# A change to a kernel

A Trainium2 kernel in raw Bass. Each change is traced through the code before it is run; then its result is given, and at the end why.

## The inputs

The reference program's inputs, by name, type and shape:

~~~text
x: float32 [8, 64, 512]
ctx_768: float32 [8, 1601, 384]
L0_xattn_Wq: float32 [512, 512]
L0_xattn_bq: float32 [512]
L0_xattn_Wk: float32 [384, 512]
L0_xattn_bk: float32 [512]
L0_xattn_Wv: float32 [384, 512]
L0_xattn_bv: float32 [512]
L0_xattn_Wo: float32 [512, 512]
L0_xattn_bo: float32 [512]
L0_attn_Wq: float32 [512, 512]
L0_attn_Wkv: float32 [512, 128]
L0_attn_Wk: float32 [128, 512]
L0_attn_Wv: float32 [128, 0]
L0_attn_Wo: float32 [512, 512]
L0_attn_q_g: float32 [32]
L0_attn_k_g: float32 [32]
L0_ffn_router_w: float32 [512, 8]
L0_ffn_router_b: float32 [8]
L0_ffn_w1: float32 [8, 512, 2048]
L0_ffn_b1: float32 [8, 2048]
L0_ffn_w2: float32 [8, 2048, 512]
L0_ffn_b2: float32 [8, 512]
~~~

## The kernel

This version passes the check below. Parts that the changes do not touch are left out, as marked.

~~~python
from contextlib import ExitStack
import concourse.bass as bass
from concourse import mybir
ALU = mybir.AluOpType
ACT = mybir.ActivationFunctionType
AX = mybir.AxisListType
F32 = mybir.dt.float32
F32R = mybir.dt.float32r
U32 = mybir.dt.uint32
I32 = mybir.dt.int32
P = 128
BANK = 512
LN_EPS = 1e-5
def kernel_body(nc, x, ctx_t, wq, bq_t, wk, bk_t, wv, bv_t, wo, bo, router_w, router_b,
                                w1, b1_t, w2, b2, out):
    B, NQ, D = x.shape
    DC, NK = ctx_t.shape[1:]
    T = B * NQ
    TT = T // P
    KD = D // P
    KC = DC // P
    HEADS, HD = 16, D // 16
# ... lines 23 to 26 left out
    E, _, HID = w1.shape
# ... lines 28 to 30 left out
    CHUNKS = len(CHUNK_TILES)
# ... lines 32 to 38 left out
    HALF = P // 2
# ... lines 40 to 48 left out
    HG = HID // (4 * P)
    HT = HID // P
# ... lines 51 to 57 stand in the diff
    BT = len(ROWS)
    MOST = -(-T // BLOCK)
    assert TT == D // P
    MAX_BLOCKS = (TOP_K * T + E * (BLOCK - 1)) // BLOCK + 1
    TABLE = MAX_BLOCKS + 1
    GROUP = 16
    ENDS = 3
# ... lines 65 to 67 left out
    xn_dram = nc.dram_tensor("xn_scratch", (T, D), F32, kind="Internal").ap()
    out_flat = out.rearrange("b q d -> (b q) d")
    x_rows = x.rearrange("b q d -> (b q) d").rearrange("(t p) d -> p t d", p=P)
    out_rows = out.rearrange("b q d -> (b q) d").rearrange("(t p) d -> p t d", p=P)
    ctx_view = ctx_t.rearrange("b (c p) n -> b p c n", p=P)
    with ExitStack() as stack:
        def sb(name, shape, dt, where=stack):
            return where.enter_context(nc.sbuf_tensor(name, shape, dt))
        def sem(name):
            return stack.enter_context(nc.semaphore(name))
        ps = stack.enter_context(nc.psum_tensor("ps", [P, 8, BANK], F32))
# ... lines 79 to 167 left out
        sel = place("sel", [P, TT, BLOCK], F32R, moe)
        xg_raw = place("xg_raw", [P, BT, D], F32, moe)
        xg_mix = place("xg_mix", [P, KD, 2, BLOCK], F32R, moe)
        pad_to(LOW, "moe_pad", moe)
        acc = place("acc", [P, TT, D], F32, moe)
# ... lines 173 to 180 left out
        y_gated = place("y_gated", [P, BT, D], F32, moe)
# ... lines 182 to 184 left out
        past = place("past", [P, TABLE, TABLE], F32, moe)
        past_n = place("past_n", [P, TABLE, TABLE], F32, moe)
# ... lines 187 to 194 left out
        before = place("before", [P, P], F32, moe)
        slot_no = place("slot_no", [P, BLOCK], F32, moe)
        b1_cur = sb("b1_cur", [P, 1, HT], F32, moe)
        token_no = sb("token_no", [P, TT], F32, moe)
        gates_e = sb("gates_e", [P, E, TT, 2], F32R, moe)
        who = sb("who", [P, 1, TT, 4], F32R, moe)
        from_end = sb("from_end", [P, TT], F32, moe)
        others = sb("others", [P, TT, E], F32, moe)
        idx_next = sb("idx_next", [P, BT], U32, moe)
        idx_cur = sb("idx_cur", [P, BT], U32, moe)
        gate_next = sb("gate_next", [P, BT], F32, moe)
        gate_cur = sb("gate_cur", [P, BT], F32, moe)
        key_raw = sb("key_raw", [P, 1, TT], F32, moe)
        key_wrap = sb("key_wrap", [P, 1, TT], F32, moe)
        key_cur = sb("key_cur", [P, 1, TT], F32, moe)
# ... lines 210 to 224 left out
        block_no = sb("block_no", [P, TABLE], F32, moe)
        count_sb = sb("count_sb", [P, E], F32, moe)
        rank_e = sb("rank_e", [P, E, TT], F32, moe)
# ... lines 228 to 233 left out
        base = sb("base", [P, TABLE], F32, moe)
        left = sb("left", [P, TABLE], F32, moe)
        left2 = sb("left2", [P, TABLE], F32, moe)
        order = sb("order", [P, TABLE], F32, moe)
        two_more = sb("two_more", [P, TABLE], F32, moe)
        owner_held = sb("owner_held", [P, TABLE], F32, moe)
        base_unordered = sb("base_unordered", [P, TABLE], F32, moe)
        limits = sb("limits", [P, ENDS], F32, moe)
        table_f = sb("table_f", [P, TABLE + ENDS], F32, moe)
        table = sb("table", [P, TABLE + ENDS], I32, moe)
# ... lines 244 to 277 left out
        gates_ready, gates_turned, gates_high, gates_split = sem("gates_ready"), sem("gates_turned"), sem("gates_high"), sem("gates_split")
# ... lines 279 to 285 stand in the diff
        b1_set, gate_set, key_set, sel_ready = sem("b1_set"), sem("gate_set"), sem("key_set"), sem("sel_ready")
        xg_high, xg_low = sem("xg_high"), sem("xg_low")
# ... lines 288 to 290 left out
        y_taken = [sem(f"y_taken{i}") for i in range(BT)]
# ... lines 292 to 302 left out
        PIECES = 2
# ... lines 304 to 324 left out
        HIDDEN_AHEAD = 2
# ... lines 326 to 333 stand in the diff
            return PIECES * (HG * b + group) + piece + 1
# ... lines 335 to 342 stand in the diff
            return pe.matmul(acc_ap, a_lo, b_hi, start=False, stop=stop)
        block = stack.enter_context(nc.Block())
        @block.sync
        def _(sp):
# ... lines 347 to 406 left out
            sp.dma_start(acc[:], x_rows).then_inc(x1_loaded, 16)
            sp.dma_start(bo_bc[:], bo.rearrange("(o n) -> o n", o=1).broadcast_to([P, D])).then_inc(bo_loaded, 16)
            sp.dma_start(rw_raw[:], router_w.rearrange("(k p) e -> p k e", p=P)).then_inc(small_loaded, 16)
            sp.dma_start(rb_bc[:], router_b.rearrange("(o n) -> o n", o=1).broadcast_to([P, E])).then_inc(small_loaded, 16)
# ... lines 411 to 414 left out
            def load_w1(e, g, slot):
                cols = slice(g * BANK, (g + 1) * BANK)
                src = w1_view[e, :, :, cols] if isinstance(e, int) else \
                    w1_view[bass.ds(e, 1), :, :, cols].rearrange("o p k h -> (o p) k h")
                sp.dma_start(w_raw[slot][:, 0], src).then_inc(w1_loaded[slot], 16)
            def load_w2(e, g, slot):
                src = w2_view[e, g] if isinstance(e, int) else \
                    w2_view[bass.ds(e, 1), g].rearrange("o p j d -> (o p) j d")
                sp.dma_start(w_raw[slot][:, 1], src).then_inc(w2_loaded[slot], 16)
            load_w1(0, 0, 0)
            load_w2(0, 0, 0)
            sp.wait_ge(pv_taken, B + 1)
            load_w1(0, 1, 1)
# ... lines 428 to 444 stand in the diff
            nc.gpsimd.memset(ident[:], 0.0).then_inc(zeroed, 1)
# ... lines 446 to 464 left out
            def split_ctx(job_plus_1, c, loaded, free=None):
# ... lines 466 to 473 left out
                nc.gpsimd.tensor_tensor(ctx_lo[slot][:, :, 0:n], ctx_raw[slot][:, :, 0:n],
                                        ctx_hi[slot][:, :, 0:n].bitcast(F32), ALU.subtract).then_inc(ctx_split, 1)
            def place_queries(b, g):
                for half in range(2):
                    for quad in range(HPG):
                        rows, cols = slice(HD * quad, HD * (quad + 1)), slice(NQ * (quad % 2), NQ * (quad % 2 + 1))
# ... lines 480 to 543 left out
            nc.gpsimd.tensor_tensor(b2_mix[CROSS_LANES, :], b2_sb[:], b2_mix[HIGH_LANES, :].bitcast(F32),
                                    ALU.subtract).then_inc(b2_split, 1)
# ... lines 546 to 551 left out
            nc.gpsimd.tensor_tensor(rw_lo[:], rw_raw[:], rw_hi[:].bitcast(F32), ALU.subtract).then_inc(rw_split, 1)
# ... lines 553 to 562 left out
            nc.gpsimd.iota(limits[:], pattern=[[GROUP, ENDS]], base=GROUP, channel_multiplier=0,
                           allow_small_or_imprecise_dtypes=True).then_inc(rows_cleared, 1)
            nc.gpsimd.memset(two_more[:], 2.0).then_inc(rows_cleared, 1)
            nc.gpsimd.memset(gate_next[:], 0.0).then_inc(rows_cleared, 1)
            nc.gpsimd.memset(idx_next[:].bitcast(F32), 0.0).then_inc(rows_cleared, 1)
            nc.gpsimd.memset(h_sum[:, :, P:BLOCK], 0.0).then_inc(rows_cleared, 1)
            pool.wait_ge(numbers_ready, 6)
# ... lines 570 to 613 stand in the diff
                nc.scalar.activation(warmed[:, i:i + 1], ones[:, 0:1], fn)
# ... lines 615 to 619 left out
            for i in range(2):
                ks = slice(i * KD // 2, (i + 1) * KD // 2)
                nc.scalar.copy(wq_hi[:, ks, :], wq_raw[:, ks, :]).then_inc(wq_high, 1)
# ... lines 623 to 627 left out
            def proj_high_part(unit, n, bank):
                kind, a, c = unit
                act.wait_ge(proj_ready, n + 1)
                if kind == "keys":
                    m = KEYS_EVEN[c]
                    for i in range(2):
                        rows = slice(i * HALF, (i + 1) * HALF)
# ... lines 635 to 673 left out
            def step(b, s, before, last=False):
                act.wait_ge(negmax_ready, STEPS * b + s + 1)
                w = KEY0[FULL]
                nc.scalar.activation(probs[:, 0:w].rearrange("p (c k) -> p c k", c=FULL),
                                     ps[:, SCORE_BANK:SCORE_BANK + FULL, 0:KEYS[0]], ACT.Exp,
                                     bias=negmax[:, 0:1], accum_out=rowsum[:, 0:1]).then_inc(exp_done, 1)
                nc.scalar.activation(probs[:, w:NK], ps[:, SCORE_BANK + FULL, 0:KEYS[FULL]], ACT.Exp,
                                     bias=negmax[:, 0:1], accum_out=rowsum[:, 1:2]).then_inc(exp_done, 1)
                has_job = not (last and s >= CHUNKS)
                if has_job:
                    job_high(b, s, range(EARLY))
                for c in range(CHUNKS):
                    act.wait_ge(pt_ready, CHUNKS * (STEPS * b + s) + c + 1)
                    n = CHUNK_TILES[c]
                    nc.scalar.copy(pt_mix[:, TILE0[c]:TILE0[c] + n, 0, :],
                                   ps[:, SCORE_BANK + c, 0:n * P].rearrange("p (t r) -> p t r", t=n)
                                   ).then_inc(pt_high, 1)
                if last and s == CHUNKS - 1:
                    act.wait_ge(scaled, B - 1)
                    context_high(slice(0, TILES_BEFORE * P))
                if has_job:
                    job_high(b, s, range(EARLY, UNITS[s % CHUNKS]))
                if last and s == CHUNKS:
                    act.wait_ge(wo_loaded, 16)
                    nc.scalar.copy(wo_hi[:], wo_raw[:]).then_inc(wo_high, 1)
# ... lines 699 to 714 left out
            def w1_high_piece(group, piece, b=0):
                slot = group % 2
                if piece == 0:
                    act.wait_ge(w1_loaded[slot], 16 * (HG // 2 * b + group // 2 + 1))
                nc.scalar.copy(w_hi[slot][:, 0, piece_of(piece), :], w_raw[slot][:, 0, piece_of(piece), :]
                               ).then_inc(w1_high, 1)
            def w2_high_piece(group, piece, b=0):
                slot = group % 2
                if piece == 0:
                    act.wait_ge(w2_loaded[slot], 16 * (HG // 2 * b + group // 2 + 1))
# ... lines 725 to 746 left out
            for lanes in (HIGH_LANES, CROSS_LANES):
# ... lines 748 to 758 stand in the diff
                                     bias=b1_cur[:, 0, c:c + 1]).then_inc(h_parted, 1)
# ... lines 760 to 762 left out
            def weight_high(b, c):
                g, i = c // 4, c % 4
                if i < 2:
# ... lines 766 to 810 stand in the diff
        @block.vector
        def _(dve):
            steps = [0]
            def step(ins):
                steps[0] += 1
                ins.then_inc(vector_step, 1)
                dve.wait_ge(vector_step, steps[0])
# ... lines 818 to 823 left out
            def normalised(src, dst, tiles, n):
# ... lines 825 to 831 left out
                for t in tiles:
                    nc.vector.tensor_scalar(dst[:, t, :], src[:, t, :], mv[:, t, 0:1], rstd[:, t:t + 1],
                                            ALU.subtract, ALU.mult).then_inc(xn_ready, 1)
# ... lines 835 to 865 left out
            def proj_low_part(unit, n, bank):
                kind, a, c = unit
                dve.wait_ge(proj_high, n + 1)
                if kind == "keys":
                    m = KEYS_EVEN[c]
                    cols = slice(KEY0[c], KEY0[c] + m)
                    for i in range(2):
                        rows, other = slice(i * HALF, (i + 1) * HALF), slice((1 - i) * HALF, (2 - i) * HALF)
# ... lines 874 to 1042 left out
            nc.vector.tensor_scalar(negtop[:], top[:, :, 0], -1.0, None, ALU.mult).then_inc(negtop_ready, 1)
# ... lines 1044 to 1053 left out
            nc.vector.scalar_tensor_tensor(out=others[:], in0=keep[:], scalar=1.0,
                                           in1=from_end[:].rearrange("p (t o) -> p t o", o=1).broadcast_to([P, TT, E]),
                                           op0=ALU.subtract, op1=ALU.mult).then_inc(vector_step, 1)
# ... lines 1057 to 1063 left out
            nc.vector.tensor_tensor(gates[:], egk[:], ginv[:].rearrange("p (t o) -> p t o", o=1).broadcast_to([P, TT, E]),
                                    ALU.mult).then_inc(gates_ready, 1)
            dve.wait_ge(gates_ready, 1)
            by_expert = gates[:].rearrange("p t e -> p e t")
            step(nc.vector.tensor_copy(gates_e[:, :, :, 0], by_expert))
            nc.vector.tensor_tensor(gates_e[:, :, :, 1], by_expert, gates_e[:, :, :, 0].bitcast(F32), ALU.subtract)
            dve.wait_ge(numbers_ready, 7)
# ... lines 1071 to 1081 stand in the diff
                dve.wait_ge(key_set, 3 * b + 2)
# ... lines 1083 to 1111 stand in the diff
            def sum_hidden(b, c, n):
                dve.wait_ge(h_parted, HT * b + c + 1)
                nc.vector.tensor_tensor(h_sum[:, c % 4, 0:n], ps[:, hidden_bank(c), 0:n], h_part[:, c % 2, 0:n],
                                        ALU.add).then_inc(h_summed, 1)
            def relu_low(b, c, n):
                dve.wait_ge(h_high, HT * b + c + 1)
                nc.vector.scalar_tensor_tensor(out=h_mix[:, c % 4, 1, 0:n], in0=h_sum[:, c % 4, 0:n], scalar=0.0,
                                               in1=h_mix[:, c % 4, 0, 0:n].bitcast(F32), op0=ALU.max,
                                               op1=ALU.subtract).then_inc(h_split, 1)
# ... lines 1121 to 1126 left out
            def sum_outputs(b, n):
                for m in range(KD):
                    dve.wait_ge(y_product, KD * b + m + 1)
                    nc.vector.tensor_reduce(yt[:, m, 0:n], ps[:, m, 0:2 * BLOCK].rearrange("p (i s) -> p s i", i=2)[:, 0:n, :],
                                            AX.X, ALU.add).then_inc(y_summed, 1)
            dve.wait_ge(rows_cleared, 5)
# ... lines 1133 to 1139 stand in the diff
                                    ALU.subtract).then_inc(gates_split, 1)
# ... lines 1141 to 1143 left out
            step(nc.vector.tensor_scalar(count_sb[:, 0:1], count_sb[:, 0:1], float(WIDE), 0.0, ALU.subtract, ALU.max))
            step(nc.vector.tensor_scalar(some[:], count, 0.0, None, ALU.is_gt))
# ... lines 1146 to 1152 left out
            by_block = lambda v: v.rearrange("p (b o) -> p b o", o=1)
            by_other = lambda v: v.rearrange("p (o e) -> p o e", o=1)
            experts_wide, blocks_wide = [P, TABLE, E], [P, TABLE, TABLE]
# ... lines 1156 to 1162 left out
            nc.vector.tensor_scalar(owner_held[:], owner[:], float(E - 1), None, ALU.min)
            nc.vector.tensor_scalar(left2[:], owner[:], 0.0, float(WIDE), ALU.is_equal, ALU.mult)
            step(nc.vector.tensor_tensor(is_past, by_block(owner[:]).broadcast_to(experts_wide),
                                         by_other(expert_no[:]).broadcast_to(experts_wide), ALU.is_equal))
            step(nc.vector.tensor_tensor(is_past_n, is_past, by_other(count).broadcast_to(experts_wide), ALU.mult))
            step(nc.vector.tensor_reduce(left[:], is_past_n, AX.X, ALU.add))
            nc.vector.scalar_tensor_tensor(out=base_unordered[:], in0=start2[:], scalar=float(BLOCK), in1=left2[:],
# ... lines 1170 to 1233 stand in the diff
        def _(pe):
# ... lines 1235 to 1249 left out
            def project(unit, n, bank):
                kind, a, c = unit
                for k in range(KC):
# ... lines 1253 to 1256 left out
                    else:
                        chunk = max(i for i in range(CHUNKS) if TILE0[i] <= a)
                        slot, r, w = chunk % 2, rows_of(a), D // 2
                        keys = slice((a - TILE0[chunk]) * P, (a - TILE0[chunk]) * P + r)
# ... lines 1261 to 1294 left out
            def output_projection(t, ks=range(KD)):
                pe.wait_ge(ot_early, GROUPS)
                for k in ks:
# ... lines 1298 to 1300 left out
                    rows = slice(t * P, (t + 1) * P)
# ... lines 1302 to 1305 left out
            def step(b, s, before, last_batch=False):
                g, n = s // 2, STEPS * b + s
                if s % 2 == 0:
                    pe.wait_ge(qbd_ready, GROUPS * b + g + 1)
                    pe.wait_ge(proj_split, key_units_done(b, g))
                for c in range(CHUNKS):
                    if before is not None:
                        pe.wait_ge(pt_split, CHUNKS * (n - 1) + c + 1)
                    m = KEYS_EVEN[c]
                    cols = slice(KEY0[c], KEY0[c] + m)
                    pe.matmul(ps[:, SCORE_BANK + c, 0:m], qbd_hi[:, s, :], k_mix[:, s, cols], start=True, stop=False)
                    pe.matmul(ps[:, SCORE_BANK + c, 0:m], qbd_lo[:, s, :], k_mix[:, s, cols], start=False,
                              stop=True).then_inc(scores_ready, 1)
                if before is not None:
                    context(*before)
                has_job = not (last_batch and s >= CHUNKS)
                if has_job:
                    run_job(b, s, range(EARLY))
                if last_batch and s >= STEPS - 2:
                    output_projection(s - (STEPS - 2), (2, 3))
                elif last_batch and s >= CHUNKS:
                    pe.wait_ge(proj_split, LAST_UNITS)
                    unread(6, 6, qbd_hi[:, s, :], k_mix[:, s, 0:BANK])
                for c in range(CHUNKS):
                    if c == 0 or c == FULL:
                        pe.wait_ge(exp_done, 2 * n + (1 if c == 0 else 2))
                    for i in range(CHUNK_TILES[c]):
                        r = rows_of(TILE0[c] + i)
                        key = KEY0[c] + i * P
                        last = pe.transpose(ps[0:r, SCORE_BANK + c, i * P:(i + 1) * P], probs[:, key:key + r], ident[:])
                    last.then_inc(pt_ready, 1)
                if last_batch and s == STEPS - 1:
                    output_projection(2, (0,))
                elif last_batch and s > CHUNKS:
                    output_projection(s - CHUNKS - 1, (0, 1))
                elif last_batch and s == CHUNKS:
                    unread(5, 6, qbd_hi[:, s, :], k_mix[:, s, 0:BANK])
                if has_job:
                    run_job(b, s, range(EARLY, UNITS[s % CHUNKS]))
# ... lines 1345 to 1401 left out
            pe.wait_ge(gates_ready, 1)
# ... lines 1403 to 1425 stand in the diff
                pe.matmul(both, hi, mix[:, :, 0:n], start=first, stop=False)
                return pe.matmul(high, lo, mix[:, 0, 0:n], start=False, stop=end)
            def hidden(b, c, n):
# ... lines 1429 to 1431 left out
                for k in range(KD):
                    if i == 0:
                        pe.wait_ge(w1_split, pieces_done(b, g, k // PIECE))
# ... lines 1435 to 1439 left out
            def outputs_by_rows(b, c):
                g, i = c // 4, c % 4
                pe.wait_ge(w2_split, pieces_done(b, g, i // PIECE))
                pe.wait_ge(h_split, HT * b + c + 1)
                if c == 0:
                    pe.wait_ge(y_summed, KD * b + KD)
                    pe.wait_ge(y_taken[0], y_taken_by(b))
# ... lines 1447 to 1450 left out
            def outputs(b, c, n):
                g, i = c // 4, c % 4
                pe.wait_ge(w2_split, pieces_done(b, g, i // PIECE))
                pe.wait_ge(h_split, HT * b + c + 1)
                for m in range(KD):
                    if c == 0:
                        pe.wait_ge(y_summed, KD * b + m + 1)
                        if m < BT:
                            pe.wait_ge(y_taken[m], y_taken_by(b))
                    cols = slice(m * P, (m + 1) * P)
                    last = doubled(m, w_hi[g % 2][:, 1, i, cols], w_lo[g % 2][:, 1, i, cols], h_mix[:, c % 4, :, :],
                                   c == 0, c == HT - 1, n)
# ... lines 1463 to 1469 stand in the diff
                        last = pe.transpose(ps[0:rows, u, m * P:(m + 1) * P], yt[:, m, u * P:u * P + rows], ident[:])
                    last.then_inc(y_turned, 1)
            pe.wait_ge(sel_ready, 1)
            for half in range(2):
                for k in range(2):
                    d = slice((2 * half + k) * P, (2 * half + k + 1) * P)
                    for t in range(TT):
                        last = pe.matmul(ps[:, 4 + half, k * BLOCK:k * BLOCK + WIDE], xn[:, t, d],
                                         sel[:, t, 0:WIDE].bitcast(F32),
# ... lines 1479 to 1482 left out
            for t in range(TT):
                pe.matmul(ps[:, t, :], gates_mix[:, t * P:(t + 1) * P], b2_mix[:], start=True,
# ... lines 1485 to 1503 stand in the diff
                        outputs_by_rows(b, c)
                hidden(b + 1, 0, ahead)
                if n > P:
                    turn_outputs(b, n)
                else:
# ... lines 1509 to 1516 stand in the diff
_INS = ["x", "ctx_t", "wq", "bq_t", "wk", "bk_t", "wv", "bv_t", "wo", "bo", "router_w", "router_b",
# ... lines 1518 to 1548 left out
~~~

## The check

Each version is built for the chip and then run in the instruction-level simulator with its race detector on. The run must end, and the outputs must be finite and agree with the reference within bounds. A version can fail by a data race, a semaphore race, a deadlock, NaN or inf, wrong values, a read of memory that it has not written, or a refusal by the build. The simulator fills memory that was never written with NaN and refuses most reads of bytes that still belong to an earlier tile.

## Change 1, to the kernel above

~~~diff
--- before.py
+++ after.py
@@ -51,7 +51,7 @@
     HIGH_LANES, CROSS_LANES, LOW_LANES = slice(0, E), slice(32, 32 + E), slice(64, 64 + E)
     LANES = 64 + E
     TOP_K = 2
-    REST = P // 4
+    REST = 3 * P // 4
     BLOCK = P + REST
     WIDE = P + P // 4
     ROWS = (P, REST)
@@ -279,7 +279,7 @@
         lanes_cleared, b2_high, b2_split, b2_product = sem("lanes_cleared"), sem("b2_high"), sem("b2_split"), sem("b2_product")
         counts_product, table_ready, keep_ready = sem("counts_product"), sem("table_ready"), sem("keep_ready")
         ranks_product = sem("ranks_product")
-        xn_stored, rows_moved = sem("xn_stored"), sem("rows_moved")
+        xn_stored, rows_moved = sem("xn_stored"), [sem(f"rows_moved{u}") for u in range(BT)]
         idx_product, idx_ready, xg_turned = sem("idx_product"), sem("idx_ready"), sem("xg_turned")
         rows_cleared = sem("rows_cleared")
         w1_high, w1_split, w2_high, w2_split = sem("w1_high"), sem("w1_split"), sem("w2_high"), sem("w2_split")
@@ -326,8 +326,8 @@
         FOUND = slice(480, 480 + 4 * BT)
         def rows_of(t):
             return P if t < KT - 1 else KLAST
-        def rows_moved_by(b):
-            return 64 * b + 64
+        def rows_moved_by(b, u):
+            return 32 * b + (48 if u == 0 else 16)
         def y_taken_by(b):
             return 1 + b
         def pieces_done(b, group, piece):
@@ -335,8 +335,11 @@
         def piece_of(piece):
             return slice(PIECE * piece, PIECE * (piece + 1))
         def ends_loaded(engine):
-            return [engine.value_load(table[0:1, TABLE + i:TABLE + i + 1], min_val=1, max_val=MAX_BLOCKS)
+            engine.wait_ge(table_ready, 1)
+            return [engine.value_load(table[0:1, TABLE + i:TABLE + i + 1], min_val=1 + i // 2, max_val=MAX_BLOCKS)
                     for i in range(ENDS)]
+        def parts(n):
+            return [(u, min(P, n - u * P)) for u in range(BT) if n > u * P]
         def three_pass(pe, acc_ap, a_hi, a_lo, b_hi, b_lo, start, stop):
             pe.matmul(acc_ap, a_hi, b_hi, start=start, stop=False)
             pe.matmul(acc_ap, a_hi, b_lo, start=False, stop=False)
@@ -428,17 +431,22 @@
             load_w2(0, 1, 1)
             sp.wait_ge(xn_ready, 2 * TT)
             sp.dma_start(xn_dram.rearrange("(t p) d -> p t d", p=P), xn[:]).then_inc(xn_stored, 16)
-            sp.wait_ge(table_ready, 1)
+            def refill(b, g, owner_next):
+                sp.wait_ge(w1_split, pieces_done(b, g, PIECES - 1))
+                load_w1(owner_next, (g + 2) % HG, g % 2)
+                sp.wait_ge(w2_split, pieces_done(b, g, PIECES - 1))
+                load_w2(owner_next, (g + 2) % HG, g % 2)
+            for g in range(HG - 2):
+                refill(0, g, 0)
             blocks = ends_loaded(sp)[2]
-            with sp.Fori(0, blocks) as b:
+            second = sp.value_load(table[0:1, 1:2], min_val=0, max_val=E - 1)
+            for g in range(HG - 2, HG):
+                refill(0, g, second)
+            with sp.Fori(1, blocks) as b:
                 expert = sp.value_load(table[0:1, bass.ds(b, 1)], min_val=0, max_val=E - 1)
                 expert_next = sp.value_load(table[0:1, bass.ds(b + 1, 1)], min_val=0, max_val=E - 1)
                 for g in range(HG):
-                    owner_next = expert if g + 2 < HG else expert_next
-                    sp.wait_ge(w1_split, pieces_done(b, g, PIECES - 1))
-                    load_w1(owner_next, (g + 2) % HG, g % 2)
-                    sp.wait_ge(w2_split, pieces_done(b, g, PIECES - 1))
-                    load_w2(owner_next, (g + 2) % HG, g % 2)
+                    refill(b, g, expert if g + 2 < HG else expert_next)
             sp.wait_ge(xn_stored, 16)
         @block.gpsimd
         def _(pool):
@@ -570,44 +578,51 @@
             for i in (0, 3):
                 last = nc.gpsimd.tensor_copy(who[:, 0, :, i], token_no[:])
             last.then_inc(numbers_ready, 1)
-            def gather_rows(b, moved):
+            def gather_rows(b, moved, n):
                 pool.wait_ge(xn_stored, 16)
                 pool.wait_ge(idx_ready, b + 1)
-                pool.reg_add(moved, moved, 32)
-                for u in range(BT):
-                    nc.gpsimd.indirect_dma_start(xg_raw[0:ROWS[u], u, :], None, xn_dram,
-                                                 bass.IndirectOffsetOnAxis(idx_next[0:ROWS[u], u:u + 1], 0),
-                                                 bounds_check=T - 1).then_inc(rows_moved, 16)
-            def add_rows(b, moved, all_moved):
+                for u, rows in parts(n):
+                    pool.reg_add(moved[u], moved[u], 16)
+                    nc.gpsimd.indirect_dma_start(xg_raw[0:rows, u, :], None, xn_dram,
+                                                 bass.IndirectOffsetOnAxis(idx_next[0:rows, u:u + 1], 0),
+                                                 bounds_check=T - 1).then_inc(rows_moved[u], 16)
+            def add_rows(b, moved, n):
                 pool.wait_ge(gate_set, b + 1)
-                pool.wait_ge(rows_moved, moved)
-                for u in range(BT):
+                for u, rows in parts(n):
+                    pool.wait_ge(rows_moved[u], moved[u])
                     pool.wait_ge(y_taken[u], y_taken_by(b + 1))
-                    if u == 0:
-                        pool.reg_add(all_moved, all_moved, 64)
-                    else:
-                        pool.reg_add(moved, moved, 32)
-                    nc.gpsimd.indirect_dma_start(out_flat, bass.IndirectOffsetOnAxis(idx_cur[0:ROWS[u], u:u + 1], 0),
-                                                 y_gated[0:ROWS[u], u, :], None, bounds_check=T - 1, compute_op=ALU.add).then_inc(rows_moved, 16)
+                    pool.reg_add(moved[u], moved[u], 16)
+                    nc.gpsimd.indirect_dma_start(out_flat, bass.IndirectOffsetOnAxis(idx_cur[0:rows, u:u + 1], 0),
+                                                 y_gated[0:rows, u, :], None, bounds_check=T - 1, compute_op=ALU.add).then_inc(rows_moved[u], 16)
             pool.wait_ge(xn_ready, 2 * TT)
-            nc.gpsimd.dma_start(out_rows, acc[:]).then_inc(rows_moved, 16)
+            nc.gpsimd.dma_start(out_rows, acc[:]).then_inc(rows_moved[0], 16)
             nc.gpsimd.memset(gates_mix[:].bitcast(F32), 0.0).then_inc(lanes_cleared, 1)
-            pool.wait_ge(rows_moved, 16)
+            pool.wait_ge(rows_moved[0], 16)
             pool.wait_ge(y_summed, TT)
-            nc.gpsimd.dma_start(out_rows, acc[:], accum_op=ALU.add).then_inc(rows_moved, 16)
-            pool.wait_ge(table_ready, 1)
-            blocks = ends_loaded(pool)[2]
-            moved, all_moved = pool.alloc_register("moved"), pool.alloc_register("all_moved")
-            pool.reg_mov(moved, 32)
-            pool.reg_mov(all_moved, 32)
-            with pool.Fori(0, blocks) as b:
+            nc.gpsimd.dma_start(out_rows, acc[:], accum_op=ALU.add).then_inc(rows_moved[0], 16)
+            moved = [pool.alloc_register(f"moved{u}") for u in range(BT)]
+            pool.reg_mov(moved[0], 32)
+            pool.reg_mov(moved[1], 0)
+            def block_rows(b, n, ahead):
                 pool.wait_ge(xg_turned, 2 * b + 2)
-                gather_rows(b + 1, moved)
-                add_rows(b, moved, all_moved)
+                gather_rows(b + 1, moved, ahead)
+                add_rows(b, moved, n)
+            large_end, wide_end, blocks = ends_loaded(pool)
+            block_rows(0, WIDE, BLOCK)
+            with pool.If(large_end > 1):
+                with pool.Fori(1, large_end) as b:
+                    block_rows(b, BLOCK, BLOCK)
+            with pool.If(wide_end > large_end):
+                with pool.Fori(large_end, wide_end) as b:
+                    block_rows(b, WIDE, WIDE)
+            with pool.If(blocks > wide_end):
+                with pool.Fori(wide_end, blocks) as b:
+                    block_rows(b, P, P)
             for i in range(2):
                 pool.wait_ge(w1_loaded[i], 16 * (HG // 2 * blocks + 1))
                 pool.wait_ge(w2_loaded[i], 16 * (HG // 2 * blocks + 1))
-            pool.wait_ge(rows_moved, all_moved)
+            for u in range(BT):
+                pool.wait_ge(rows_moved[u], moved[u])
         @block.scalar
         def _(act):
             def warm(fn, i):
@@ -748,11 +763,12 @@
                 nc.scalar.copy(gates_mix[lanes, :], ps[0:E, 3, :]).then_inc(gates_high, 1)
             for piece in range(PIECES):
                 w1_high_piece(1, piece)
-            def gathered_high(b):
+            def gathered_high(b, n):
                 for half in range(2):
                     act.wait_ge(xg_turned, 2 * b + half + 1)
-                    nc.scalar.copy(xg_mix[:, 2 * half:2 * half + 2, 0, :],
-                                   ps[:, 4 + half, 0:2 * BLOCK].rearrange("p (k s) -> p k s", k=2)).then_inc(xg_high, 1)
+                    nc.scalar.copy(xg_mix[:, 2 * half:2 * half + 2, 0, 0:n],
+                                   ps[:, 4 + half, 0:2 * BLOCK].rearrange("p (k s) -> p k s", k=2)[:, :, 0:n]
+                                   ).then_inc(xg_high, 1)
             def low_term(b, c, n):
                 act.wait_ge(h_ready, HT * b + c + 1)
                 nc.scalar.activation(h_part[:, c % 2, 0:n], ps[:, hidden_bank(c), BLOCK:BLOCK + n], ACT.Identity,
@@ -766,45 +782,54 @@
                     w1_high_piece(g + 1, i, b)
                 else:
                     w2_high_piece(g + 1, i - 2, b)
-            def gate_rows(b):
+            def gate_rows(b, n):
                 act.wait_ge(gate_set, b + 1)
-                act.wait_ge(rows_moved, rows_moved_by(b))
-                for u in range(BT):
+                for u, rows in parts(n):
+                    act.wait_ge(rows_moved[u], rows_moved_by(b, u))
                     act.wait_ge(y_turned, BT * b + u + 1)
-                    nc.scalar.activation(y_gated[0:ROWS[u], u, :], ps[0:ROWS[u], u, :], ACT.Identity,
-                                         scale=gate_cur[0:ROWS[u], u:u + 1]).then_inc(y_taken[u], 1)
+                    nc.scalar.activation(y_gated[0:rows, u, :], ps[0:rows, u, :], ACT.Identity,
+                                         scale=gate_cur[0:rows, u:u + 1]).then_inc(y_taken[u], 1)
+                if n <= P:
+                    act.sem_inc(y_taken[1], 1)
             def take_bias_product(t):
                 act.wait_ge(b2_product, t + 1)
                 nc.scalar.copy(acc[:, t, :], ps[:, t, :]).then_inc(y_summed, 1)
-            gathered_high(0)
-            act.wait_ge(rows_moved, 16)
+            gathered_high(0, WIDE)
+            act.wait_ge(rows_moved[0], 16)
             act.wait_ge(b1_set, 1)
             for c in range(HIDDEN_AHEAD):
                 take_bias_product(2 * c)
                 low_term(0, c, WIDE)
                 take_bias_product(2 * c + 1)
                 relu_high(0, c, WIDE)
-            def block_high(b, n, ahead):
+            def block_high(b, n, ahead, ends=None):
                 for c in range(HIDDEN_AHEAD, HT):
                     low_term(b, c, n)
                     if c == HT - 1:
                         relu_high(b, c, n)
-                        gathered_high(b + 1)
+                        gathered_high(b + 1, ahead)
                     weight_high(b, c)
                     if c < HT - 1:
                         relu_high(b, c, n)
+                    if ends is not None and c == 9:
+                        ends.extend(ends_loaded(act))
                 act.wait_ge(b1_set, b + 2)
                 low_term(b + 1, 0, ahead)
                 weight_high(b + 1, 0)
                 relu_high(b + 1, 0, ahead)
-                gate_rows(b)
+                gate_rows(b, n)
                 low_term(b + 1, 1, ahead)
                 weight_high(b + 1, 1)
                 relu_high(b + 1, 1, ahead)
-            act.wait_ge(table_ready, 1)
-            wide_end, large_end, blocks = ends_loaded(act)
-            with act.Fori(0, wide_end) as b:
-                block_high(b, WIDE, BLOCK)
+            ends = []
+            block_high(0, WIDE, BLOCK, ends)
+            large_end, wide_end, blocks = ends
+            with act.If(large_end > 1):
+                with act.Fori(1, large_end) as b:
+                    block_high(b, BLOCK, BLOCK)
+            with act.If(wide_end > large_end):
+                with act.Fori(large_end, wide_end) as b:
+                    block_high(b, WIDE, WIDE)
             with act.If(blocks > wide_end):
                 with act.Fori(wide_end, blocks) as b:
                     block_high(b, P, P)
@@ -1071,11 +1096,10 @@
             dve.wait_ge(ranks_product, 1)
             step(nc.vector.tensor_tensor(rank_e[:], ps[:, 4, 0:TT * E].rearrange("p (t e) -> p e t", t=TT),
                                          others[:].rearrange("p t e -> p e t"), ALU.add))
-            def select(b, ranks, first_rank, gates_of, most=None):
+            def select(b, ranks, first_rank, gates_of, n):
                 nc.vector.scalar_tensor_tensor(out=who[:, 0, :, 1:3],
                                                in0=ranks.rearrange("p o (t i) -> p (o t) i", i=1).broadcast_to([P, TT, 2]),
-                                               scalar=first_rank if most is None else most, in1=gates_of.bitcast(F32),
-                                               op0=ALU.is_ge if most is None else ALU.is_lt, op1=ALU.mult)
+                                               scalar=first_rank, in1=gates_of.bitcast(F32), op0=ALU.is_ge, op1=ALU.mult)
                 nc.vector.tensor_scalar(key_raw[:], ranks, first_rank, None, ALU.subtract).then_inc(key_set, 1)
                 dve.wait_ge(key_set, 3 * b + 1)
                 nc.vector.tensor_scalar(key_wrap[:], key_raw[:], 0.0, float(T), ALU.is_lt, ALU.mult).then_inc(key_set, 1)
@@ -1083,29 +1107,28 @@
                 nc.vector.tensor_tensor(key_cur[:], key_raw[:], key_wrap[:], ALU.add).then_inc(key_set, 1)
                 dve.wait_ge(key_set, 3 * b + 3)
                 for t in range(TT):
-                    last = nc.vector.tensor_scalar(sel[:, t, :], slot_no[:], key_cur[:, 0, t:t + 1], None, ALU.is_equal)
+                    last = nc.vector.tensor_scalar(sel[:, t, 0:n], slot_no[:, 0:n], key_cur[:, 0, t:t + 1], None, ALU.is_equal)
                 last.then_inc(sel_ready, 1)
-            def take_rows(b):
+            def take_rows(b, size):
                 dve.wait_ge(idx_product, b + 1)
-                for u in range(BT):
-                    n = ROWS[u]
+                for u, n in parts(size):
                     found = ps[0:n, 5, FOUND].rearrange("p (u i) -> p u i", i=4)[:, u:u + 1, :]
                     nc.vector.tensor_copy(idx_next[0:n, u:u + 1], found[:, :, 0])
                     last = nc.vector.tensor_reduce(gate_next[0:n, u:u + 1], found[:, :, 1:3], AX.X, ALU.add)
                 last.then_inc(idx_ready, 1)
-            def rows_in_use(b):
+            def rows_in_use(b, n):
                 dve.wait_ge(idx_ready, b + 1)
-                for u in range(BT):
+                for u, _ in parts(n):
                     dve.wait_ge(y_taken[u], y_taken_by(b))
-                dve.wait_ge(rows_moved, 64 * b + 32)
-                nc.vector.tensor_copy(idx_cur[:], idx_next[:])
-                nc.vector.tensor_copy(gate_cur[:], gate_next[:]).then_inc(gate_set, 1)
-            def gathered_low(b):
+                    dve.wait_ge(rows_moved[u], rows_moved_by(b, u) - 16)
+                nc.vector.tensor_copy(idx_cur[:, 0:len(parts(n))], idx_next[:, 0:len(parts(n))])
+                nc.vector.tensor_copy(gate_cur[:, 0:len(parts(n))], gate_next[:, 0:len(parts(n))]).then_inc(gate_set, 1)
+            def gathered_low(b, n):
                 for half in range(2):
                     dve.wait_ge(xg_high, 2 * b + half + 1)
-                    nc.vector.tensor_tensor(xg_mix[:, 2 * half:2 * half + 2, 1, :],
-                                            ps[:, 4 + half, 0:2 * BLOCK].rearrange("p (k s) -> p k s", k=2),
-                                            xg_mix[:, 2 * half:2 * half + 2, 0, :].bitcast(F32), ALU.subtract
+                    nc.vector.tensor_tensor(xg_mix[:, 2 * half:2 * half + 2, 1, 0:n],
+                                            ps[:, 4 + half, 0:2 * BLOCK].rearrange("p (k s) -> p k s", k=2)[:, :, 0:n],
+                                            xg_mix[:, 2 * half:2 * half + 2, 0, 0:n].bitcast(F32), ALU.subtract
                                             ).then_inc(xg_low, 1)
             def take_bias(expert):
                 nc.vector.tensor_copy(b1_cur[:], b1_sb[:, expert, :]).then_inc(b1_set, 1)
@@ -1133,7 +1156,7 @@
             dve.sem_inc(h_summed, HIDDEN_AHEAD)
             for u in range(BT):
                 dve.sem_inc(y_taken[u], 1)
-            select(0, rank_e[:, 0:1, :], 0.0, gates_e[:, 0, :, :], most=float(WIDE))
+            select(0, rank_e[:, 0:1, :], 0.0, gates_e[:, 0, :, :], WIDE)
             w1_low_piece(0, 1)
             dve.wait_ge(gates_high, 2)
             nc.vector.tensor_tensor(gates_mix[LOW_LANES, :], ps[0:E, 3, :], gates_mix[HIGH_LANES, :].bitcast(F32),
@@ -1170,64 +1193,79 @@
                                            op0=ALU.mult, op1=ALU.add)
             step(nc.vector.scalar_tensor_tensor(out=start[:], in0=start2[:], scalar=float(-BLOCK), in1=left[:],
                                                 op0=ALU.mult, op1=ALU.add))
-            step(nc.vector.scalar_tensor_tensor(out=order[:], in0=start[:], scalar=0.0, in1=two_more[:],
-                                                op0=ALU.is_le, op1=ALU.add))
-            nc.vector.tensor_scalar(left[:], start[:], float(P), -2.0, ALU.is_gt, ALU.mult)
-            step(nc.vector.scalar_tensor_tensor(out=left2[:], in0=start[:], scalar=float(2 * T), in1=order[:],
-                                                op0=ALU.is_gt, op1=ALU.add))
-            step(nc.vector.tensor_tensor(order[:], left2[:], left[:], ALU.add))
-            step(nc.vector.scalar_tensor_tensor(out=left[:], in0=order[:], scalar=float(GROUP), in1=block_no[:],
-                                                op0=ALU.mult, op1=ALU.add))
             keys = left[:]
-            step(nc.vector.tensor_tensor(past[:], by_other(keys).broadcast_to(blocks_wide),
-                                         by_block(keys).broadcast_to(blocks_wide), ALU.is_le))
-            step(nc.vector.tensor_reduce(order[:], past[:], AX.X, ALU.add))
-            step(nc.vector.tensor_tensor(past[:], by_other(order[:]).broadcast_to(blocks_wide),
-                                         by_block(block_no[:]).broadcast_to(blocks_wide), ALU.is_equal))
-            step(nc.vector.tensor_tensor(past_n[:], past[:], by_other(owner_held[:]).broadcast_to(blocks_wide), ALU.mult))
-            step(nc.vector.tensor_reduce(table_f[:, 0:TABLE], past_n[:], AX.X, ALU.add))
-            ends = past_n[:, 0:ENDS, :]
-            step(nc.vector.tensor_tensor(ends, by_other(keys).broadcast_to([P, ENDS, TABLE]),
-                                         by_block(limits[:]).broadcast_to([P, ENDS, TABLE]), ALU.is_lt))
-            step(nc.vector.tensor_reduce(start2[:, 0:ENDS], ends, AX.X, ALU.add))
-            step(nc.vector.tensor_scalar(table_f[:, TABLE:TABLE + ENDS], start2[:, 0:ENDS], 1.0, None, ALU.add))
-            nc.vector.tensor_copy(table[:], table_f[:]).then_inc(table_ready, 1)
-            step(nc.vector.tensor_tensor(past_n[:], past[:], by_other(base_unordered[:]).broadcast_to(blocks_wide), ALU.mult))
-            step(nc.vector.tensor_reduce(base[:], past_n[:], AX.X, ALU.add))
+            def order_blocks():
+                step(nc.vector.scalar_tensor_tensor(out=order[:], in0=start[:], scalar=0.0, in1=two_more[:],
+                                                    op0=ALU.is_le, op1=ALU.add))
+                nc.vector.tensor_scalar(left[:], start[:], float(P), -1.0, ALU.is_gt, ALU.mult)
+                step(nc.vector.tensor_scalar(left2[:], start[:], float(WIDE), -1.0, ALU.is_gt, ALU.mult))
+                step(nc.vector.tensor_tensor(left[:], left[:], left2[:], ALU.add))
+                step(nc.vector.tensor_tensor(order[:], order[:], left[:], ALU.add))
+                step(nc.vector.scalar_tensor_tensor(out=left[:], in0=order[:], scalar=float(GROUP), in1=block_no[:],
+                                                    op0=ALU.mult, op1=ALU.add))
+                step(nc.vector.tensor_tensor(past[:], by_other(keys).broadcast_to(blocks_wide),
+                                             by_block(keys).broadcast_to(blocks_wide), ALU.is_le))
+                step(nc.vector.tensor_reduce(order[:], past[:], AX.X, ALU.add))
+            def list_blocks():
+                step(nc.vector.tensor_tensor(past[:], by_other(order[:]).broadcast_to(blocks_wide),
+                                             by_block(block_no[:]).broadcast_to(blocks_wide), ALU.is_equal))
+                step(nc.vector.tensor_tensor(past_n[:], past[:], by_other(owner_held[:]).broadcast_to(blocks_wide), ALU.mult))
+                step(nc.vector.tensor_reduce(table_f[:, 0:TABLE], past_n[:], AX.X, ALU.add))
+                ends = past_n[:, 0:ENDS, :]
+                step(nc.vector.tensor_tensor(ends, by_other(keys).broadcast_to([P, ENDS, TABLE]),
+                                             by_block(limits[:]).broadcast_to([P, ENDS, TABLE]), ALU.is_lt))
+                step(nc.vector.tensor_reduce(start2[:, 0:ENDS], ends, AX.X, ALU.add))
+                step(nc.vector.tensor_scalar(table_f[:, TABLE:TABLE + ENDS], start2[:, 0:ENDS], 1.0, None, ALU.add))
+                step(nc.vector.tensor_tensor(past_n[:], past[:], by_other(base_unordered[:]).broadcast_to(blocks_wide), ALU.mult))
+                step(nc.vector.tensor_reduce(base[:], past_n[:], AX.X, ALU.add))
+                nc.vector.tensor_copy(table[:], table_f[:]).then_inc(table_ready, 1)
             take_bias(slice(0, 1))
-            gathered_low(0)
+            gathered_low(0, WIDE)
             for piece in range(PIECES):
                 w2_low_piece(0, piece)
-            take_rows(0)
-            dve.wait_ge(table_ready, 1)
-            wide_end, large_end, blocks = ends_loaded(dve)
-            def block_low(b, n):
-                expert_next = dve.value_load(table[0:1, bass.ds(b + 1, 1)], min_val=0, max_val=E - 1)
+            def block_low(b, n, ahead, ends=None):
+                if ends is None:
+                    expert_next = dve.value_load(table[0:1, bass.ds(b + 1, 1)], min_val=0, max_val=E - 1)
                 for c in range(HT):
                     sum_hidden(b, c, n)
                     if c == HT - 1:
                         relu_low(b, c, n)
-                        gathered_low(b + 1)
+                        gathered_low(b + 1, ahead)
                     weight_low(b, c)
                     if c < HT - 1:
                         relu_low(b, c, n)
+                    if ends is not None and c == 0:
+                        order_blocks()
+                    if ends is not None and c == 1:
+                        take_rows(b, n)
+                        list_blocks()
                     if c == 3:
+                        if ends is not None:
+                            ends.extend(ends_loaded(dve))
+                            expert_next = dve.value_load(table[0:1, 1:2], min_val=0, max_val=E - 1)
                         select(b + 1, rank_e[:, bass.ds(expert_next, 1), :], base[:, bass.ds(b + 1, 1)],
-                               gates_e[:, bass.ds(expert_next, 1), :, :].rearrange("p o t i -> p (o t) i"))
+                               gates_e[:, bass.ds(expert_next, 1), :, :].rearrange("p o t i -> p (o t) i"), ahead)
                     if c == 7:
-                        rows_in_use(b)
+                        rows_in_use(b, n)
                         dve.wait_ge(gate_set, b + 1)
-                        take_rows(b + 1)
+                        take_rows(b + 1, ahead)
                 take_bias(bass.ds(expert_next, 1))
                 if n > P:
                     sum_outputs(b, n)
                 else:
                     dve.sem_inc(y_summed, KD)
-            with dve.Fori(0, wide_end) as b:
-                block_low(b, WIDE)
+            ends = []
+            block_low(0, WIDE, BLOCK, ends)
+            large_end, wide_end, blocks = ends
+            with dve.If(large_end > 1):
+                with dve.Fori(1, large_end) as b:
+                    block_low(b, BLOCK, BLOCK)
+            with dve.If(wide_end > large_end):
+                with dve.Fori(large_end, wide_end) as b:
+                    block_low(b, WIDE, WIDE)
             with dve.If(blocks > wide_end):
                 with dve.Fori(wide_end, blocks) as b:
-                    block_low(b, P)
+                    block_low(b, P, P)
             for c in range(HIDDEN_AHEAD):
                 sum_hidden(blocks, c, P)
         @block.tensor
@@ -1403,23 +1441,23 @@
             for t in range(TT):
                 last = pe.transpose(ps[0:E, 3, t * P:(t + 1) * P], gates[:, t, :], ident[:])
             last.then_inc(gates_turned, 1)
-            def find_rows(b):
+            def find_rows(b, n):
                 pe.wait_ge(sel_ready, b + 1)
-                for u in range(BT):
+                for u, rows in parts(n):
                     for t in range(TT):
-                        last = pe.matmul(ps[0:ROWS[u], 5, FOUND.start + 4 * u:FOUND.start + 4 * u + 4],
-                                         sel[:, t, u * P:u * P + ROWS[u]], who[:, 0, t, :], start=(t == 0), stop=(t == TT - 1))
+                        last = pe.matmul(ps[0:rows, 5, FOUND.start + 4 * u:FOUND.start + 4 * u + 4],
+                                         sel[:, t, u * P:u * P + rows], who[:, 0, t, :], start=(t == 0), stop=(t == TT - 1))
                 last.then_inc(idx_product, 1)
-            def turn_rows(b, moved):
-                pe.wait_ge(rows_moved, moved)
-                for u in range(BT):
-                    n = ROWS[u]
+            def turn_rows(b, size):
+                for u, _ in parts(size):
+                    pe.wait_ge(rows_moved[u], rows_moved_by(b - 1, u))
+                for u, n in parts(size):
                     for half in range(2):
                         for k in range(2):
                             d = slice((2 * half + k) * P, (2 * half + k + 1) * P)
                             last = pe.transpose(ps[:, 4 + half, k * BLOCK + u * P:k * BLOCK + u * P + n],
                                                 xg_raw[0:n, u, d], ident[0:n, 0:n])
-                        if u == BT - 1:
+                        if (u + 1) * P >= size:
                             last.then_inc(xg_turned, 1)
             def doubled(bank, hi, lo, mix, first, end, n):
                 both, high = ps[:, bank, 0:2 * BLOCK].rearrange("p (i s) -> p i s", i=2)[:, :, 0:n], ps[:, bank, 0:n]
@@ -1463,7 +1501,7 @@
                     if c == HT - 1:
                         last.then_inc(y_product, 1)
             def turn_outputs(b, n):
-                for u, rows in enumerate((P, n - P)):
+                for u, rows in parts(n):
                     for m in range(KD):
                         if u == 0:
                             pe.wait_ge(y_summed, KD * (b + 1) + m + 1)
@@ -1485,19 +1523,19 @@
                           stop=True).then_inc(b2_product, 1)
             for c in range(HIDDEN_AHEAD):
                 hidden(0, c, WIDE)
-            find_rows(0)
-            pe.wait_ge(table_ready, 1)
-            wide_end, large_end, blocks = ends_loaded(pe)
-            def block(b, n, ahead):
+            find_rows(0, WIDE)
+            def block(b, n, ahead, ends=None):
                 for c in range(HT):
                     if c + HIDDEN_AHEAD < HT:
                         hidden(b, c + HIDDEN_AHEAD, n)
                     if c == 4:
                         pe.wait_ge(y_taken[1], y_taken_by(b))
-                        find_rows(b + 1)
+                        find_rows(b + 1, ahead)
+                    if ends is not None and c == 9:
+                        ends.extend(ends_loaded(pe))
                     if c == HT - 3:
                         pe.wait_ge(y_taken[0], y_taken_by(b))
-                        turn_rows(b + 1, rows_moved_by(b))
+                        turn_rows(b + 1, ahead)
                     if n > P:
                         outputs(b, c, n)
                     else:
@@ -1509,8 +1547,15 @@
                     pe.wait_ge(y_product, KD * (b + 1))
                     pe.sem_inc(y_turned, BT)
                 hidden(b + 1, 1, ahead)
-            with pe.Fori(0, wide_end) as b:
-                block(b, WIDE, BLOCK)
+            ends = []
+            block(0, WIDE, BLOCK, ends)
+            large_end, wide_end, blocks = ends
+            with pe.If(large_end > 1):
+                with pe.Fori(1, large_end) as b:
+                    block(b, BLOCK, BLOCK)
+            with pe.If(wide_end > large_end):
+                with pe.Fori(large_end, wide_end) as b:
+                    block(b, WIDE, WIDE)
             with pe.If(blocks > wide_end):
                 with pe.Fori(wide_end, blocks) as b:
                     block(b, P, P)
~~~

### Trace

1. Hunks in order.
 - `REST` 32 → 96, so `BLOCK` 160 → 224 and `ROWS` = (128, 96); `WIDE` stays 160.
 - `rows_moved` becomes two semaphores; `rows_moved_by(b, u)` = 32b+48 or 32b+16.
 - `ends_loaded` waits on `table_ready`; `parts(n)` is new.
 - SP peels block 0 through `refill`.
 - Pool: `gather_rows`, `add_rows` and the end wait go per part; three loops (BLOCK, WIDE, P).
 - ACT: `gathered_high`, `gate_rows` and `block_high` take sizes; `sem_inc(y_taken[1])` when n ≤ P.
 - DVE: `select`, `take_rows`, `rows_in_use`, `gathered_low` take sizes; block ordering moves into block 0.
 - PE: `find_rows`, `turn_rows`, `turn_outputs` and the loops likewise.

2. PSUM widths. `0:2 * BLOCK` is 448 of 512 fp32, and `FOUND` is 480..488 in bank 5. The turned rows end at 224+128+96 = 448, so they miss `FOUND`. `parts(160)` gives (0,128),(1,32); `parts(224)` gives (0,128),(1,96); `parts(128)` only (0,128). `sel` grows 4·64·4 = 1024 B and `xg_mix` 4·2·64·4 = 2048 B per partition. The layout totals are left out, so no space sum can be formed.

3. Block order. The key class is 2 + (start≤0) − (start>128) − (start>160): large 0, wide 1, small 2, empty 3. With `limits` 16, 32, 48 and the added 1, the ends are `large_end`, `wide_end`, `blocks`, unpacked in that order everywhere. `min_val=1 + i // 2` asks at least 2 only of `blocks`. Block 0 covers at most 160 of 1024 pairs (T = 512 if D = 512, `TOP_K` 2), so a second block exists.

4. Does dropping `most` alter gates of block 0? `sel[:, t, 0:n]` has only slots 0..159, so a rank of 160 or more matches no slot and its gate is not summed.

5. Is the table ready without a deadlock? DVE writes it in `list_blocks` at c = 1 of block 0. SP first runs `refill(0,0,0)` and `refill(0,1,0)`, which need splits DVE makes up to about c = 3, and DVE does not need the table's readers before that. PE and ACT load the ends at c = 9; PE's `find_rows(1)` at c = 4 needs `sel_ready` 2, given by DVE at c = 3. DVE's c = 3 needs only early hidden products. No cycle appears in the printed lines.

6. Sizes where phases change. The last large block has `ahead` = 224 while the next runs n = 160. PE's `hidden(b+1, 0, ahead)` and ACT's `low_term(b+1, 0, ahead)` both use 224. ACT's `relu_high` may cover 224 columns of `h_sum` where DVE's `sum_hidden` wrote 160; `memset(h_sum[:, :, P:BLOCK], 0.0)` covers those columns, and DVE waits `rows_cleared` 5. Later, `outputs` reads only 0:n.

7. Counts of `rows_moved[0]`. Store 16, accumulate 32. Block 0: gather(1) 48, add(0) 64. Block b: gather(b+1) gives 32b+48, which is `rows_moved_by(b, 0)`. For part 1: gather(1) 16, add(0) 32, gather(2) 48, fitting 32b+16. `rows_in_use(b)` asks 32b+32 and 32b, which mean add(b−1) complete. The final waits use `moved[u]`, which stops growing for part 1 in the P loop. The counts hold.

8. Is `idx_next` free when `take_rows(b+1)` rewrites it? For column 0, `rows_in_use(b)` waits through gather(b). In a P block, column 1 is not rewritten, because `parts(128)` has only u = 0. `idx_cur` and `y_gated` part 1 are likewise untouched then.

9. Are the accumulates into `out_flat` from different blocks ordered? Formerly `pool.wait_ge(rows_moved, moved)` stood before both parts, with `moved` counting every earlier gather and add of both parts. Now, for u = 0, `pool.wait_ge(rows_moved[u], moved[u])` counts part 0 alone. In a block with n > 128 another chain remains: `pool.wait_ge(gate_set, b + 1)` follows DVE's `rows_in_use`, which waits both parts, and for u = 1 the value 32b means add(b−1, 1) has landed. So BLOCK → BLOCK and BLOCK → WIDE are ordered.

10. Now the first P block. Say block 0 is WIDE, block 1 is WIDE and block 2 is P, with `wide_end` = 2. Pool in block 1 issues add(1, 0) and add(1, 1); the latter takes `rows_moved[1]` from 48 to 64. In block 2, `rows_in_use(2, P)` loops over `parts(P)`, so DVE waits only `rows_moved[0]` ≥ 96. `gate_set` 3 therefore does not say that `rows_moved[1]` has reached 64. Pool's add(2, 0) then waits `rows_moved[0]` ≥ 112 and `y_taken[0]` ≥ 4.

11. Does another wait imply `rows_moved[1]` ≥ 64? ACT's `gate_rows(2, P)` waits only u = 0. PE's `turn_rows(2, WIDE)` in block 1 asked 48, which is gather(2), not add(1, 1). `turn_rows(3, P)` asks part 0 only. `y_taken[1]` comes from ACT's activation or `sem_inc`, neither of which is completion of the add. The next wait on `rows_moved[1]` itself is the end loop `pool.wait_ge(rows_moved[u], moved[u])`, after all the adds. No printed wait on `rows_moved[1]` asks for 64 before then.

12. Does issue from one Pool queue order the two? The Trainium skill's DMA page says two DMAs through the same engine are not ordered, and that an accumulating DMA beside another access of the same bytes must wait on the earlier one's semaphore. So issue order alone does not order add(1, 1) and add(2, 0), both read-modify-writes of `out`.

13. Can they name the same rows? Slots with no kept token appear to be filled by other tokens, with gate zero, so add(1, 1) has 32 rows and add(2, 0) has 128 of T rows. If T = 512, about 8 shared rows are expected by chance, and a top-2 token may genuinely be in both. The two parts of one block were already unordered but have distinct rows, so row-exact checking would have let the earlier form through. If block 0 is followed at once by P blocks, add(0, 1) and add(1, 0) can share rows in the same way.

14. Remaining places. `act.sem_inc(y_taken[1], 1)` gives one increment per P block, matching PE's `y_taken_by(b)`. `turn_outputs` parts agree with `gate_rows`. `past` staying alive into block 0 depends on `place`, whose layout is left out.

15. Weighing: the only edge left in doubt is the lost wait on part 1's own count at the change to P blocks. It depends on the data having a P block, and on the detector following indirect accumulates. In time, the add has a long block in which to land, so wrong values are unlikely. The forecast is a data race on `out`.

Verdict before the run: it fails with a data race (chance of passing: 40 in 100).

### Result

The version passed the check. It also gave the right result on a Trainium2 chip.

## Why change 1 passed

A near version failed with a data race:

~~~text
RaceCondition: Single-core race (core 0)
WRITE(idx_cur) without proper synchronization with prior op READ(idx_cur) that updates rows_moved1 to 160, but this WRITE only waited on rows_moved1 >= 144.
Prior Instruction I-927 :  PL DMACopy out=[dt.float32@out_0_dram_set:[[512, 512], [1, 512]]] in=[dt.float32@y_gated_set+512:[[1024, 32], [1, 512]], dt.uint32@idx_cur_set+1:[[2, 32], [1, 1]], R[Pool_val_511_925]] queue=qPoolDynamic mode=Copy oob_is_err=True cce_op=AluOpType.add single_packet=False ant_dge_precooked=False  update:S[rows_moved1]+=16
[cut]
~~~

From that version to this one:

~~~diff
--- before.py
+++ after.py
@@ -1122,6 +1122,6 @@
                     dve.wait_ge(y_taken[u], y_taken_by(b))
                     dve.wait_ge(rows_moved[u], rows_moved_by(b, u) - 16)
-                nc.vector.tensor_copy(idx_cur[:], idx_next[:])
-                nc.vector.tensor_copy(gate_cur[:], gate_next[:]).then_inc(gate_set, 1)
+                nc.vector.tensor_copy(idx_cur[:, 0:len(parts(n))], idx_next[:, 0:len(parts(n))])
+                nc.vector.tensor_copy(gate_cur[:, 0:len(parts(n))], gate_next[:, 0:len(parts(n))]).then_inc(gate_set, 1)
             def gathered_low(b, n):
                 for half in range(2):
@@ -1450,6 +1450,7 @@
                 last.then_inc(idx_product, 1)
             def turn_rows(b, size):
+                for u, _ in parts(size):
+                    pe.wait_ge(rows_moved[u], rows_moved_by(b - 1, u))
                 for u, n in parts(size):
-                    pe.wait_ge(rows_moved[u], rows_moved_by(b - 1, u))
                     for half in range(2):
                         for k in range(2):
~~~

The weakest point is the first small block (n = `P`) after a larger one. `rows_in_use(b, n)` waits only for the parts in `parts(n)`, so in a small block it does not wait for the previous block's part 1 add, which may still be reading column 1 of `idx_cur`. `idx_cur[:, 0:len(parts(n))]` then writes column 0 only, and for that column `dve.wait_ge(rows_moved[u], rows_moved_by(b, u) - 16)` covers the earlier add.

The near version copied `idx_cur[:]`. Its message names I-927, a 32-row add reading from `idx_cur_set+1`, which is column 1, and raising `rows_moved1` to 160. Part 1 of add(b) ends at 32b + 32, so b = 4, a `WIDE` block; the write is likely block 5's. The 144 it had is gather(5), likely inherited through `turn_rows`.

The rule comes from the message: the overwrite must be ordered after the reading DMA, whose completion here is `rows_moved1` at 160. Before the change, `dve.wait_ge(rows_moved, 64 * b + 32)` counted both parts and protected the full copy.

Each moved wait in `turn_rows` still precedes its own part's transposes, and part 1's now precedes part 0's as well; for block 5 it asks for 144 in both versions, not 160, so the move does not explain the message.

The trace in hindsight. Steps 9 to 13 found that Pool's wait no longer counts part 1, and step 15 took it for a checker failure. Its forecast, "a data race on `out`", assumed that the accumulating DMAs of step 12 were unordered. In the earlier code both adds of one block went out with only a `y_taken` wait between them, none on the first add's completion, and it passed. Step 13 noticed that and explained it by row-exact checking of their distinct rows.

By the Trainium skill's DMA page, a write landing inside another accumulate on the same row is lost.

Step 8 reached the place that decides the case, "`idx_cur` and `y_gated` part 1 are likewise untouched", but did not quote the slice or set it beside step 10's missing `rows_moved[1]` wait.

To carry over. When one DMA semaphore is split per part and waits follow only the parts in use, check that each buffer write is narrowed to those same parts, since an earlier, larger block's DMA may still be reading the rest.
